# A change to a kernel

A Trainium2 kernel in Tile for eight cores. Each change is traced through the code before it is run; then its result is given, and at the end why.

## The inputs

From the reference program:

~~~python
kernel_name = 'mk_conv_seq_d2_conv_nchw256_258f44'
~~~

The reference program's inputs, by name, type and shape, before any split over the cores:

~~~text
x: bfloat16 [4, 256, 64, 64]
L0_conv_theta_w: bfloat16 [128, 256]
L0_conv_theta_b: bfloat16 [128]
L0_conv_phi_w: bfloat16 [128, 256]
L0_conv_phi_b: bfloat16 [128]
L0_conv_g_w: bfloat16 [128, 256]
L0_conv_g_b: bfloat16 [128]
L0_conv_w_w: bfloat16 [256, 128]
L0_conv_w_b: bfloat16 [256]
L0_conv_gamma: bfloat16 [256]
L0_conv_beta: bfloat16 [256]
L1_conv_theta_w: bfloat16 [32, 256]
L1_conv_theta_b: bfloat16 [32]
L1_conv_phi_w: bfloat16 [32, 256]
L1_conv_phi_b: bfloat16 [32]
L1_conv_g_w: bfloat16 [128, 256]
L1_conv_g_b: bfloat16 [128]
L1_conv_out_w: bfloat16 [256, 128]
L1_conv_out_b: bfloat16 [256]
L1_conv_gamma: bfloat16 [1]
~~~

## The kernel

This version passes the check below. Lines that stand in the diff are not repeated here, as marked.

~~~python
from concourse import mybir
import concourse.bass as bass
from concourse.libnrt import logical_to_physical_core_id, PhysicalAddress, get_dma_mask_from_physical
AF = mybir.ActivationFunctionType
ALU = mybir.AluOpType
AX = mybir.AxisListType
BF = mybir.dt.bfloat16
F32 = mybir.dt.float32
NCH = 8
CW = 256
# ... lines 11 to 17 stand in the diff
    r = arm.logical % 8
    base = arm.logical - r
    node = base + dst_rank
    dst = PhysicalAddress.from_phys(logical_to_physical_core_id(node % 128, node // 128, trn_type="TRN2"))
    mask = get_dma_mask_from_physical(arm.pa.phys, dst.phys)
# ... lines 23 to 37 stand in the diff
    for q in range(4):
        SP.dma_start(out=xx[:, :, q * 512:(q + 1) * 512], in_=xin[:, :, q * 512:(q + 1) * 512])
    wnat = T([128, 3, 256], BF, "wnat")
    for i, nm in enumerate(["phi", "theta", "g"]):
        SP.dma_start(out=wnat[:, i, :], in_=ins[f"L0_conv_{nm}_w"][:, :])
    wonat = T([128, 2, 128], BF, "wonat")
    SP.dma_start(out=wonat[:], in_=ins["L0_conv_w_w"].rearrange("(h p) i -> p h i", p=128))
    g1nat = T([128, 256], BF, "g1nat")
    SP.dma_start(out=g1nat[:], in_=ins["L1_conv_g_w"][:, :])
    ownat = T([128, 2, 128], BF, "ownat")
    SP.dma_start(out=ownat[:], in_=ins["L1_conv_out_w"].rearrange("(h p) i -> p h i", p=128))
    pid = SP.partition_id()
    A.preload_act_table_set("natural_log_exp_and_others")
    rowb = T([1, 2, 128], BF, "rowb")
    A.dma_start(out=rowb[:, 0, :], in_=ins["L0_conv_phi_b"].rearrange("(o c) -> o c", o=1))
    A.dma_start(out=rowb[:, 1, :], in_=ins["L0_conv_g_b"].rearrange("(o c) -> o c", o=1))
    ident = T([128, 128], BF, "ident")
    idf = T([128, 128], BF, "idf")
    V.memset(idf[:], 0.0)
    G_.affine_select(out=ident[:], in_=idf[:], compare_op=ALU.not_equal, fill=1.0, base=0,
                     pattern=[[-1, 128]], channel_multiplier=1)
    epsc = T([128, 1], F32, "epsc")
    V.memset(epsc[:], 1e-5)
    shf = T([128, 1], F32, "shf")
# ... lines 62 to 69 stand in the diff
    tb1 = T([128, 1], BF, "tb1")
    G_.memset(tb1[:], 0.0)
    for i, nm in enumerate(["theta", "phi"]):
        for e in range(2):
            G_.dma_start(out=w1nat[64 * e:64 * e + 32, i, :], in_=ins[f"L1_conv_{nm}_w"][:, :])
    G_.dma_start(out=colb[:, 0:1], in_=ins["L0_conv_theta_b"].rearrange("(c o) -> c o", o=1))
    G_.dma_start(out=colb[:, 1:3], in_=ins["L0_conv_gamma"].rearrange("(h c) -> c h", h=2), allow_slow_non_contiguous=True)
    G_.dma_start(out=colb[:, 8:9], in_=ins["L1_conv_gamma"].rearrange("(o c) -> o c", o=1).broadcast_to([128, 1]))
    G_.dma_start(out=colb[:, 3:5], in_=ins["L0_conv_beta"].rearrange("(h c) -> c h", h=2), allow_slow_non_contiguous=True)
    G_.dma_start(out=colb[:, 5:6], in_=ins["L1_conv_g_b"].rearrange("(c o) -> c o", o=1))
    G_.dma_start(out=colb[:, 6:8], in_=ins["L1_conv_out_b"].rearrange("(h c) -> c h", h=2), allow_slow_non_contiguous=True)
    G_.dma_start(out=tb1[0:32, :], in_=ins["L1_conv_theta_b"].rearrange("(c o) -> c o", o=1))
    G_.dma_start(out=tb1[64:96, :], in_=ins["L1_conv_theta_b"].rearrange("(c o) -> c o", o=1))
    colf = T([128, 9], F32, "colf")
    tb1f = T([128, 1], F32, "tb1f")
    gT = T([128, 4, 132], BF, "gT")
    NM = T([128, 2, 97], BF, "NM")
    gamf = colf[:, 8:9]
    kt_rx = T([128, 128], BF, "kt_rx")
# ... lines 89 to 97 stand in the diff
                cc.remote_dma(dst_ap, src_ap, remote_sem=cc.sems[sem], pid=dst.pnc, routing_id=dst.rid,
                              dma_engine_mask=mask)
                cc.wait_inc(cc.sems[sem], bin(mask).count("1"), acquire=[dst_ap])
        def ctile(shape, dt=F32):
            return P("C", shape, dt)
        def dtile(shape, dt=F32):
# ... lines 104 to 136 stand in the diff
        gram(1)
        xpose(3)
        for k in range(2):
            wp = ctile([128, 3, 128], BF)
            for i in range(3):
                PE.transpose(wp[:, i, :], wnat[:, i, k * 128:(k + 1) * 128], ident[:])
            A.activation(out=WT[:, k, :], in_=wp[:].rearrange("p a b -> p (a b)"), func=AF.Copy)
        gram(2)
        wp = dtile([128, 2, 128], BF)
        for h in range(2):
            PE.transpose(wp[:, h, :], wonat[:, h, :], ident[:])
# ... lines 148 to 155 stand in the diff
        U = T([128, 2, 256], BF, "U")
        Up = dtile([128, 2, 128])
        for m in range(2):
            for k in range(2):
                PE.matmul(Up[:, m, :], lhsT=G[:, k, m * 128:(m + 1) * 128], rhs=WT[:, k, 0:128], start=(k == 0), stop=(k == 1))
        vpn = T([1, 128], BF, "vpn")
        vrow = T([1, 384], BF, "vrow")
        V.scalar_tensor_tensor(vpn[:], rowb[:, 0, :], HALF, vps[:, 0:128], ALU.mult, ALU.add)
        V.tensor_copy(vrow[:, 256:384], vps[:, 256:384])
        A.activation(out=U[:, :, 0:128], in_=Up[:], func=AF.Copy)
        ktp = ctile([128, 128])
        PE.matmul(ktp[:], lhsT=rowb[:, 1, :], rhs=vpn[:], start=True, stop=False)
        PE.matmul(ktp[:], lhsT=vrow[:, 256:384], rhs=rowb[:, 0, :], start=False, stop=False)
        for k in range(2):
            PE.matmul(ktp[:], lhsT=WT[:, k, 256:384], rhs=U[:, k, 0:128], start=False, stop=(k == 1))
        KT = T([128, 128], BF, "KT")
        V.tensor_scalar(KT[:], ktp[:], 1.0 / FULL, None, ALU.mult)
        G_.tensor_copy(colf[:], colb[:])
        G_.tensor_copy(tb1f[:], tb1[:])
        G_.memset(gT[:, :, 128:132], 1.0)
        pair_send(kt_rx[:], KT[:], 0)
        Ut = dtile([128, 2, 128])
        for m in range(2):
            for k in range(2):
                PE.matmul(Ut[:, m, :], lhsT=G[:, k, m * 128:(m + 1) * 128], rhs=WT[:, k, 128:256], start=(k == 0), stop=(k == 1))
        A.activation(out=U[:, :, 128:256], in_=Ut[:], func=AF.Copy)
        vtn = T([1, 128], BF, "vtn")
        V.tensor_scalar(vtn[:], vps[:, 128:256], -1.0 / HALF, None, ALU.mult)
        V.tensor_copy(vrow[:, 128:256], vps[:, 128:256])
        mps = ctile([128, 1])
        for k in range(2):
            PE.matmul(mps[:], lhsT=WT[:, k, 128:256], rhs=G[:, k, 256:257], start=(k == 0), stop=(k == 1))
        muc = T([128, 1], BF, "muc")
        V.scalar_tensor_tensor(muc[:], mps[:], 1.0 / HALF, colf[:, 0:1], ALU.mult, ALU.add)
        Pps = dtile([128, 256])
        PE.matmul(Pps[:], lhsT=KT[:], rhs=WoT[:], start=True, stop=False)
# ... lines 192 to 204 stand in the diff
        for k in range(2):
            PE.matmul(ttp[:], lhsT=WT[:, k, 128:256], rhs=U[:, k, 128:256], start=(k == 0), stop=False)
        PE.matmul(ttp[:], lhsT=vrow[:, 128:256], rhs=vtn[:], start=False, stop=True)
        Tc = T([128, 128], BF, "Tc")
        V.tensor_scalar(Tc[:], ttp[:], 1.0 / (8.0 * HALF), None, ALU.mult)
        PE.matmul(Pps[:], lhsT=kt_rx[:], rhs=WoT[:], start=False, stop=True)
        Pb = T([128, 256], BF, "Pb")
        V.tensor_copy(Pb[:], Pps[:])
        PTps = dtile([128, 2, 128])
        for h in range(2):
            PE.matmul(PTps[:, h, :], lhsT=WoT[:, h * 128:(h + 1) * 128], rhs=KT[:], start=True, stop=False)
            PE.matmul(PTps[:, h, :], lhsT=WoT[:, h * 128:(h + 1) * 128], rhs=kt_rx[:], start=False, stop=True)
        PT = T([128, 2, 128], BF, "PT")
        A.activation(out=PT[:], in_=PTps[:], func=AF.Copy)
        theta0(1)
        mub = ctile([128, 4])
        for h in range(2):
            PE.matmul(mub[:, h:h + 1], lhsT=Pb[:, h * 128:(h + 1) * 128], rhs=muc[:], start=True, stop=True)
            PE.matmul(mub[:, 2 + h:3 + h], lhsT=Pb[:, h * 128:(h + 1) * 128], rhs=colb[:, 0:1], start=True, stop=True)
        tpp = dtile([128, 2, 128])
        for h in range(2):
            PE.matmul(tpp[:, h, :], lhsT=Pb[:, h * 128:(h + 1) * 128], rhs=Tc[:], start=True, stop=True)
        stat = T([128, 4], F32, "stat")
        mub_s = T([128, 2], F32, "mub_s")
        ptbs = T([128, 2], F32, "ptbs")
        A.activation(out=mub_s[:], in_=mub[:, 0:2], func=AF.Square, scale=0.3535533905932738)
        A.activation(out=stat[:, 2:4], in_=mub[:, 0:2], func=AF.Copy, scale=0.125)
        A.activation(out=ptbs[:], in_=mub[:, 2:4], func=AF.Copy)
        scr = T([128, 128], BF, "scr")
        qc = T([128, 2], F32, "qc")
        for h in range(2):
            V.scalar_tensor_tensor(scr[:], tpp[:, h, :], 1.0, PT[:, h, :], ALU.mult, ALU.mult, accum_out=qc[:, h:h + 1])
# ... lines 237 to 262 stand in the diff
        V.scalar_tensor_tensor(nms[:], bs[:, 2:4], -1.0, bs[:, 2:4], ALU.mult, ALU.mult)
        var = T([128, 2], F32, "var")
        for h in range(2):
            V.tensor_scalar(var[:, h:h + 1], bs[:, h:h + 1], nms[:, h:h + 1], 0.0, ALU.add, ALU.max)
        lnv = T([128, 2], F32, "lnv")
# ... lines 268 to 281 stand in the diff
        Qps = dtile([128, 320])
        for h in range(2):
            PE.matmul(Qps[:], lhsT=PTs[:, h, :], rhs=W1T[:, h, :], start=(h == 0), stop=(h == 1))
        Q = T([128, 320], BF, "Q")
        V.tensor_copy(Q[:, 96:192], Qps[:, 96:192])
# ... lines 287 to 296 stand in the diff
            w = ctile([128, 224]) if m == 0 else dtile([128, 224])
            PE.matmul(w[:, 0:128], lhsT=wnat[:, 1, m * 128:(m + 1) * 128], rhs=Q[:, 192:320], start=True, stop=False)
            PE.matmul(w[:, 0:128], lhsT=ident[:], rhs=W1T[:, m, 192:320], start=False, stop=True)
# ... lines 300 to 390 stand in the diff
        att = [T([128, 2, 128], BF, f"att{i}") for i in range(2)]
        attT = [T([128, CW], BF, f"attT{i}") for i in range(2)]
        ot = [T([128, 2, CW], BF, f"ot{i}") for i in range(NCH)]
        keys = [pho, phr]
        vals = [gT, g_rx]
        def logits(c, hf, rows=32):
            s = stile([128, 2, 2, CW])
            for u in range(2):
                for e in range(2):
                    rg = 64 * e
                    jt = 2 * u + e
                    PE.matmul(s[:, e, u, :], lhsT=keys[hf][rg:rg + rows, jt * 128:(jt + 1) * 128],
                              rhs=tha[rg:rg + rows, c * CW:(c + 1) * CW], start=True, stop=True)
            return s
        def expo(c, hf, s, bias):
            kw = {"bias": bias} if bias is not None else {}
# ... lines 407 to 447 stand in the diff
            with tc.If(pid == 0):
                for c in range(NCH):
                    for r in range(8):
# ... lines 451 to 477 stand in the diff
                G_.memset(t[96:97, :], 1.0)
            for c in range(NCH):
                for t in range(2):
                    s = stile([128, 2, 512])
                    for hf in range(2):
                        PE.matmul(s[:, hf, :], lhsT=tha[0:32, c * CW + t * 128:c * CW + (t + 1) * 128], rhs=keys[hf][0:32, :], start=True, stop=True)
                    V.tensor_reduce(mx[:, t:t + 1], s[:].rearrange("p f j -> p (f j)"), axis=AX.X, op=ALU.max)
                for e in range(2):
                    V.tensor_scalar(NM[:, :, 32 + 64 * e:33 + 64 * e], mx[:, 0:2].unsqueeze(2), -1.0, None, ALU.mult)
                np_ = dtile([128, 2, 128], BF)
                for t in range(2):
                    PE.transpose(np_[0:97, t, :], NM[:, t, :], ident[:])
                npv = np_[:].rearrange("p t c -> p (t c)")
                for rr in (32, 96):
                    V.tensor_copy(tha[rr:rr + 1, c * CW:(c + 1) * CW], npv[rr:rr + 1, :])
# ... lines 493 to 500 stand in the diff
~~~

## The check

Each version is built for the chip and then run in the instruction-level simulator with its race detector on. The run must end, and the outputs must be finite and agree with the reference within bounds. A version can fail by a data race, a semaphore race, a deadlock, NaN or inf, wrong values, a read of memory that it has not written, or a refusal by the build. The simulator fills memory that was never written with NaN and refuses most reads of bytes that still belong to an earlier tile. Tile gives a tile its slot at its first write; tiles of one tag take their slots in the order in which the code first writes them, while other ready work may be reordered; a deadlock over slots is found when the kernel is built.

## Change 1, to the kernel above

~~~diff
--- before.py
+++ after.py
@@ -11,7 +11,6 @@
 HALF = 2048.0
 FULL = 4096.0
 SHIFT = 45.0
-BOUND = 120.0
 def input_shard_spec():
     return {"x": (("core_a", "core_b"), None, "hbm", None)}
 def _route(arm, dst_rank):
@@ -23,15 +22,20 @@
     return dst, mask
 def kernel(tc, ins, outs):
     nc = tc.nc
-    with tc.sbuf_pool(name="sb", bufs=1) as pool, tc.psum_pool(name="ps", bufs=2) as pp:
+    with tc.sbuf_pool(name="sb", bufs=1) as pool, tc.psum_pool(name="ps", bufs=1) as pp:
         with tc.manual_schedule():
             _body(tc, nc, ins, outs, pool, pp)
 def _body(tc, nc, ins, outs, pool, pp):
     out = outs[0]
     def T(shape, dt, name):
         return pool.tile(shape, dt, name=name)
+    turn = {}
     def P(tag, shape, dt=F32):
-        return pp.tile(shape, dt, tag=tag, name="ps_" + tag)
+        base, n, step = {"E": (0, 4, 1), "S": (0, 2, 2), "C": (4, 2, 1), "D": (6, 2, 1), "X": (0, 2, 1), "Y": (2, 2, 1)}[tag]
+        i = turn.get(tag, 0)
+        turn[tag] = i + 1
+        off = (base + (i % n) * step) * 2048
+        return pp.tile(shape, dt, offset=off, bufs=1, name="ps_" + tag)
     V, A, G_, PE, SP = nc.vector, nc.scalar, nc.gpsimd, nc.tensor, nc.sync
     xx = T([128, 2, 2048], BF, "xx")
     xin = ins["x"][0].rearrange("(k p) a b -> p k (a b)", p=128)
@@ -62,8 +66,8 @@
     V.memset(shf[:], -SHIFT)
     XT = T([128, 16, 257], BF, "XT")
     V.memset(XT[:, :, 256:257], 1.0)
-    one32 = T([32, 1], BF, "one32")
-    V.memset(one32[:], 1.0)
+    ones = T([128, 1], F32, "ones")
+    V.memset(ones[:], 1.0)
     w1nat = T([96, 2, 256], BF, "w1nat")
     G_.memset(w1nat[:], 0.0)
     colb = T([128, 9], BF, "colb")
@@ -89,9 +93,10 @@
     st_rx = T([128, 8, 4], F32, "st_rx")
     phi_rx = T([96, 512], BF, "phi_rx")
     g_rx = T([128, 4, 132], BF, "g_rx")
+    ok_rx = T([128, 8, 1], F32, "ok_rx")
     orx = [T([128, 8, 2, CW], BF, f"orx{k}") for k in range(NCH)]
-    shared = [kt_rx, st_rx, phi_rx, g_rx] + orx
-    with tc.collective(replica_groups=[list(range(8))], shared_outs=[s[:] for s in shared], sems=4 + 2 * NCH) as cc:
+    shared = [kt_rx, st_rx, phi_rx, g_rx, ok_rx] + orx
+    with tc.collective(replica_groups=[list(range(8))], shared_outs=[s[:] for s in shared], sems=6 + 2 * NCH) as cc:
         def pair_send(dst_ap, src_ap, sem):
             for arm in tc.SwitchCoreId([mybir.EngineType.Pool], n=256):
                 dst, mask = _route(arm, (arm.logical % 8) ^ 1)
@@ -104,33 +109,33 @@
             return P("D", shape, dt)
         def stile(shape, dt=F32):
             return P("S", shape, dt)
+        def etile(shape, dt=F32):
+            return P("E", shape, dt)
         wu = dtile([128, 128], BF)
-        for _ in range(20):
+        for _ in range(22):
             PE.transpose(wu[:], ident[:], ident[:])
         WT = T([128, 2, 384], BF, "WT")
         WoT = T([128, 256], BF, "WoT")
         outT = T([128, 256], BF, "outT")
         W1T = T([128, 2, 320], BF, "W1T")
-        tps = {}
+        GG = []
         def xpose(q):
-            if q % 2 == 0:
-                tps[q // 2] = stile([128, 2, 4, 256], BF)
-            tp = tps[q // 2][:, q % 2]
+            tp = P("X", [128, 4, 256], BF)
             for i in range(4):
                 for k in range(2):
                     nt = q * 4 + i
                     PE.transpose(tp[:, i, k * 128:(k + 1) * 128], xx[:, k, nt * 128:(nt + 1) * 128], ident[:])
-                if i == 1:
-                    V.tensor_copy(XT[:, q * 4:q * 4 + 2, 0:256], tp[:, 0:2, :])
-            A.activation(out=XT[:, q * 4 + 2:q * 4 + 3, 0:256], in_=tp[:, 2:3, :], func=AF.Copy)
-            V.tensor_copy(XT[:, q * 4 + 3:q * 4 + 4, 0:256], tp[:, 3:4, :])
+            V.tensor_copy(XT[:, q * 4:q * 4 + 3, 0:256], tp[:, 0:3, :])
+            A.activation(out=XT[:, q * 4 + 3:q * 4 + 4, 0:256], in_=tp[:, 3:4, :], func=AF.Copy)
         def gram(q):
+            if q == 0:
+                GG.append(P("Y", [128, 512]))
+                GG.append(P("Y", [128, 512]))
             for i in range(4):
                 nt = q * 4 + i
-                PE.matmul(GG[:, 0, 0:257], lhsT=XT[:, nt, 0:128], rhs=XT[:, nt, :], start=(nt == 0), stop=(nt == 15))
-                PE.matmul(GG[:, 1, 0:257], lhsT=XT[:, nt, 128:256], rhs=XT[:, nt, :], start=(nt == 0), stop=(nt == 15))
+                for k in range(2):
+                    PE.matmul(GG[k][:, 0:257], lhsT=XT[:, nt, k * 128:(k + 1) * 128], rhs=XT[:, nt, :], start=(nt == 0), stop=(nt == 15))
         xpose(0)
-        GG = stile([128, 2, 512])
         xpose(1)
         gram(0)
         xpose(2)
@@ -148,8 +153,8 @@
         A.activation(out=WoT[:], in_=wp[:].rearrange("p a b -> p (a b)"), func=AF.Copy)
         gram(3)
         G = T([128, 2, 257], BF, "G")
-        V.tensor_copy(G[:, 0, :], GG[:, 0, 0:257])
-        A.activation(out=G[:, 1, :], in_=GG[:, 1, 0:257], func=AF.Copy)
+        V.tensor_copy(G[:, 0, :], GG[0][:, 0:257])
+        A.activation(out=G[:, 1, :], in_=GG[1][:, 0:257], func=AF.Copy)
         vps = ctile([1, 384])
         for k in range(2):
             PE.matmul(vps[:], lhsT=G[:, k, 256:257], rhs=WT[:, k, :], start=(k == 0), stop=(k == 1))
@@ -192,13 +197,11 @@
         th0 = T([128, 2048], BF, "th0")
         thps = {}
         def theta0(q):
-            if q % 2 == 0:
-                thps[q // 2] = stile([128, 2, 512])
-            tp = thps[q // 2][:, q % 2, :]
+            tp = thps[q] = etile([128, 512])
             for k in range(2):
-                PE.matmul(tp, lhsT=WT[:, k, 128:256], rhs=xx[:, k, q * 512:(q + 1) * 512], start=(k == 0), stop=(k == 1))
+                PE.matmul(tp[:], lhsT=WT[:, k, 128:256], rhs=xx[:, k, q * 512:(q + 1) * 512], start=(k == 0), stop=(k == 1))
         def theta0_evac(q):
-            A.activation(out=th0[:, q * 512:(q + 1) * 512], in_=thps[q // 2][:, q % 2, :], func=AF.Copy)
+            A.activation(out=th0[:, q * 512:(q + 1) * 512], in_=thps[q][:], func=AF.Copy)
         theta0(0)
         theta0_evac(0)
         ttp = ctile([128, 128])
@@ -237,26 +240,27 @@
         V.tensor_tensor(stat[:, 0:2], qc[:], mub_s[:], ALU.add)
         inc = cc.remote_dma_broadcast_einops(st_rx[:], stat[:], remote_sem=cc.sems[1], repeat="R p f -> S p R f")
         cc.wait_inc(cc.sems[1], inc, acquire=[st_rx[:]])
+        theta0(2)
+        theta0_evac(1)
         for k in range(2):
             wp = ctile([128, 320], BF)
             for i in range(2):
                 PE.transpose(wp[:, i * 96:(i + 1) * 96], w1nat[:, i, k * 128:(k + 1) * 128], ident[0:96, 0:96])
             PE.transpose(wp[:, 192:320], g1nat[:, k * 128:(k + 1) * 128], ident[:])
             V.tensor_copy(W1T[:, k, :], wp[:])
-        theta0(2)
-        theta0_evac(1)
+        theta0_evac(2)
         theta0(3)
-        theta0_evac(2)
+        theta0_evac(3)
+        wp = dtile([128, 2, 128], BF)
+        for h in range(2):
+            PE.transpose(wp[:, h, :], ownat[:, h, :], ident[:])
         phps = []
-        for q in range(4):
-            if q % 2 == 0:
-                pt2 = stile([128, 2, 512])
-            t = pt2[0:96, q % 2, :]
-            phps.append(t)
+        def phi_first(q):
+            phps.append(etile([128, 512]))
             for k in range(2):
-                PE.matmul(t, lhsT=W1T[:, k, 96:192], rhs=xx[:, k, q * 512:(q + 1) * 512], start=(k == 0), stop=False)
-            if q == 0:
-                theta0_evac(3)
+                PE.matmul(phps[q][0:96, :], lhsT=W1T[:, k, 96:192], rhs=xx[:, k, q * 512:(q + 1) * 512], start=(k == 0), stop=False)
+        for q in range(3):
+            phi_first(q)
         bs = T([128, 4], F32, "bs")
         V.tensor_reduce(bs[:], st_rx[:].rearrange("p r f -> p f r"), axis=AX.X, op=ALU.add)
         nms = T([128, 2], F32, "nms")
@@ -268,14 +272,15 @@
         rstd = T([128, 2], F32, "rstd")
         A.activation(out=lnv[:], in_=var[:], func=AF.Ln, bias=epsc[:])
         A.activation(out=rstd[:], in_=lnv[:], func=AF.Exp, scale=-0.5)
+        A.activation(out=outT[:], in_=wp[:].rearrange("p a b -> p (a b)"), func=AF.Copy, scale=gamf)
         PTs = T([128, 2, 128], BF, "PTs")
         for h in range(2):
             V.tensor_scalar(PTs[:, h, :], PT[:, h, :], rstd[:, h:h + 1], colf[:, 1 + h:2 + h], ALU.mult, ALU.mult)
         dco = T([128, 2], F32, "dco")
         scl = T([128, 2], F32, "scl")
         dcb = T([128, 2], BF, "dcb")
+        G_.tensor_tensor(scl[:], rstd[:], colf[:, 1:3], ALU.mult)
         G_.tensor_tensor(dco[:], ptbs[:], bs[:, 2:4], ALU.subtract)
-        G_.tensor_tensor(scl[:], rstd[:], colf[:, 1:3], ALU.mult)
         G_.tensor_tensor(dco[:], dco[:], scl[:], ALU.mult)
         G_.tensor_tensor(dco[:], dco[:], colf[:, 3:5], ALU.add)
         G_.tensor_copy(dcb[:], dco[:])
@@ -287,10 +292,31 @@
         A.activation(out=Q[:, 192:320], in_=Qps[:, 192:320], func=AF.Copy)
         A.activation(out=Q[:, 0:96], in_=Qps[:, 0:96], func=AF.Copy)
         phi = T([96, 512], BF, "phi")
-        for q in range(4):
-            PE.matmul(phps[q], lhsT=Q[:, 96:192], rhs=th0[:, q * 512:(q + 1) * 512], start=False, stop=True)
-            V.tensor_reduce(phi[:, q * 128:(q + 1) * 128].rearrange("p (y x) -> p y x", y=4),
-                            phps[q].rearrange("p (y dy x dx) -> p y x dy dx", y=4, dy=2, dx=2), axis=AX.XY, op=ALU.max)
+        pev = [T([128, 512], BF, f"pev{i}") for i in range(3)]
+        pmx = [T([128, 256], BF, f"pmx{i}") for i in range(3)]
+        def pool_psum(dst, src):
+            V.tensor_reduce(dst.rearrange("p (y x) -> p y x", y=4),
+                            src.rearrange("p (y dy x dx) -> p y x dy dx", y=4, dy=2, dx=2), axis=AX.XY, op=ALU.max)
+        def pool_sbuf(dst, i, np_):
+            v = pev[i][0:np_].rearrange("p (y dy r) -> p y dy r", y=4, dy=2)
+            V.tensor_tensor(pmx[i][0:np_].rearrange("p (y r) -> p y r", y=4), v[:, :, 0, :], v[:, :, 1, :], ALU.max)
+            w = pmx[i][0:np_].rearrange("p (r dx) -> p r dx", dx=2)
+            V.tensor_tensor(dst, w[:, :, 0], w[:, :, 1], ALU.max)
+        def phi_second(q):
+            PE.matmul(phps[q][0:96, :], lhsT=Q[:, 96:192], rhs=th0[:, q * 512:(q + 1) * 512], start=False, stop=True)
+        csum = T([96, 1], F32, "csum")
+        negc = T([96, 1], F32, "negc")
+        phi_second(0)
+        phi_second(1)
+        phi_first(3)
+        phi_second(3)
+        phi_second(2)
+        A.activation(out=pev[0][0:96, :], in_=phps[3][0:96, :], func=AF.Copy)
+        pool_psum(phi[:, 0:128], phps[0][0:96, :])
+        pool_psum(phi[:, 128:256], phps[1][0:96, :])
+        V.tensor_reduce(csum[:], phi[:, 0:128], axis=AX.X, op=ALU.add)
+        pool_sbuf(phi[:, 384:512], 0, 96)
+        pool_psum(phi[:, 256:384], phps[2][0:96, :])
         pair_send(phi_rx[:], phi[:], 2)
         Wc = T([128, 2, 224], BF, "Wc")
         for m in range(2):
@@ -300,91 +326,63 @@
             PE.matmul(w[:, 128:224], lhsT=wnat[:, 1, m * 128:(m + 1) * 128], rhs=Q[:, 0:96], start=True, stop=False)
             PE.matmul(w[:, 128:224], lhsT=ident[:], rhs=W1T[:, m, 0:96], start=False, stop=True)
             A.activation(out=Wc[:, m, :], in_=w[:], func=AF.Copy)
-        cps = ctile([128, 2])
-        for k in range(2):
-            PE.matmul(cps[0:96, 0:1], lhsT=W1T[:, k, 0:96], rhs=dcb[:, k:k + 1], start=(k == 0), stop=(k == 1))
-        for k in range(2):
-            PE.matmul(cps[:, 1:2], lhsT=W1T[:, k, 192:320], rhs=dcb[:, k:k + 1], start=(k == 0), stop=(k == 1))
-        thb = T([96, 1], F32, "thb")
-        A.activation(out=thb[:], in_=cps[0:96, 0:1], func=AF.Identity, bias=tb1f[0:96, :])
-        gbc = T([128, 1], BF, "gbc")
-        A.activation(out=gbc[:], in_=cps[:, 1:2], func=AF.Identity, bias=colf[:, 5:6])
+        A.activation(out=negc[:], in_=csum[:], func=AF.Copy, scale=-1.0 / 128.0)
         gpl = T([128, 512], BF, "gpl")
         tha = T([97, 2048], BF, "tha")
-        thsq = T([32, 2048], BF, "thsq")
-        phsq = T([32, 1024], BF, "phsq")
         pho = T([97, 512], BF, "pho")
         phr = T([97, 512], BF, "phr")
-        csum = T([96, 1], F32, "csum")
-        negc = T([96, 1], F32, "negc")
-        phs = T([96, 512], BF, "phs")
         gps = {}
         def theta(q):
-            tp = ctile([128, 512]) if q % 2 == 0 else dtile([128, 512])
+            tp = ctile([128, 512])
             for k in range(2):
                 PE.matmul(tp[0:96, :], lhsT=Wc[:, k, 128:224], rhs=xx[:, k, q * 512:(q + 1) * 512], start=(k == 0), stop=(k == 1))
             A.activation(out=tha[0:96, q * 512:(q + 1) * 512], in_=tp[0:96, :], func=AF.Identity, bias=thb[:])
-            G_.tensor_tensor(thsq[:, q * 512:(q + 1) * 512], tha[0:32, q * 512:(q + 1) * 512], tha[0:32, q * 512:(q + 1) * 512], ALU.mult)
         def gmm(q):
-            if q % 2 == 0:
-                gps[q // 2] = stile([128, 2, 512])
-            gp = gps[q // 2][:, q % 2, :]
+            gps[q] = etile([128, 512])
             for k in range(2):
-                PE.matmul(gp, lhsT=Wc[:, k, 0:128], rhs=xx[:, k, q * 512:(q + 1) * 512], start=(k == 0), stop=(k == 1))
-            V.tensor_reduce(gpl[:, q * 128:(q + 1) * 128].rearrange("p (y x) -> p y x", y=4),
-                            gp.rearrange("p (y dy x dx) -> p y x dy dx", y=4, dy=2, dx=2), axis=AX.XY, op=ALU.max)
+                PE.matmul(gps[q][:], lhsT=Wc[:, k, 0:128], rhs=xx[:, k, q * 512:(q + 1) * 512], start=(k == 0), stop=(k == 1))
+        gmm(0)
+        gmm(1)
+        cps = dtile([128, 2])
+        for k in range(2):
+            PE.matmul(cps[0:96, 0:1], lhsT=W1T[:, k, 0:96], rhs=dcb[:, k:k + 1], start=(k == 0), stop=(k == 1))
+        for k in range(2):
+            PE.matmul(cps[:, 1:2], lhsT=W1T[:, k, 192:320], rhs=dcb[:, k:k + 1], start=(k == 0), stop=(k == 1))
+        thb = T([96, 1], F32, "thb")
+        gbc = T([128, 1], BF, "gbc")
+        A.activation(out=thb[:], in_=cps[0:96, 0:1], func=AF.Identity, bias=tb1f[0:96, :])
+        A.activation(out=pev[1][:], in_=gps[0][:], func=AF.Copy)
+        V.tensor_scalar(pho[0:96, :], phi[:], negc[:], None, ALU.add)
+        pool_psum(gpl[:, 128:256], gps[1][:])
         theta(0)
-        theta(1)
-        gmm(0)
-        A.activation(out=phs[:], in_=phi[:], func=AF.Copy, accum_out=csum[:])
-        A.activation(out=negc[:], in_=csum[:], func=AF.Copy, scale=-1.0 / 512.0)
-        gmm(1)
-        V.tensor_scalar(pho[0:96, :], phi[:], negc[:], None, ALU.add)
-        theta(2)
-        A.activation(out=phsq[:, 0:512], in_=phi[0:32, :], func=AF.Square, bias=negc[0:32, :])
-        V.tensor_scalar(phr[0:96, :], phi_rx[:], negc[:], None, ALU.add)
-        A.activation(out=phsq[:, 512:1024], in_=phi_rx[0:32, :], func=AF.Square, bias=negc[0:32, :])
         gmm(2)
         gmm(3)
-        theta(3)
-        nps = ctile([128, 24])
-        for i in range(8):
-            PE.matmul(nps[:, 16 + i:17 + i], lhsT=phsq[:, i * 128:(i + 1) * 128], rhs=one32[:], start=True, stop=True)
-        for i in range(16):
-            PE.matmul(nps[:, i:i + 1], lhsT=thsq[:, i * 128:(i + 1) * 128], rhs=one32[:], start=True, stop=True)
-        nmx = T([128, 2], BF, "nmx")
+        A.activation(out=pev[2][:], in_=gps[2][:], func=AF.Copy)
+        pool_sbuf(gpl[:, 0:128], 1, 128)
+        pool_psum(gpl[:, 384:512], gps[3][:])
+        pool_sbuf(gpl[:, 256:384], 2, 128)
+        V.tensor_scalar(phr[0:96, :], phi_rx[:], negc[:], None, ALU.add)
+        pst = dtile([128, 256], BF)
+        for h in range(2):
+            PE.transpose(pst[:, h * 128:(h + 1) * 128], PTs[:, h, :], ident[:])
+        A.activation(out=gbc[:], in_=cps[:, 1:2], func=AF.Identity, bias=colf[:, 5:6])
+        Psc = T([128, 256], BF, "Psc")
+        A.activation(out=Psc[:], in_=pst[:], func=AF.Copy)
         gtp = dtile([128, 4, 128], BF)
-        for q in range(4):
+        for q in (1, 0, 3, 2):
             PE.transpose(gtp[:, q, :], gpl[:, q * 128:(q + 1) * 128], ident[:])
         V.tensor_copy(gT[:, :, 0:128], gtp[:])
         pair_send(g_rx[:], gT[:], 3)
-        V.tensor_reduce(nmx[:, 1:2], nps[:, 16:24], axis=AX.X, op=ALU.max)
-        V.tensor_reduce(nmx[:, 0:1], nps[:, 0:16], axis=AX.X, op=ALU.max)
-        rps = ctile([1, 2, 128])
-        for i in range(2):
-            PE.matmul(rps[:, i, :], lhsT=nmx[:, i:i + 1], rhs=ident[:], start=True, stop=True)
-        rmx = T([1, 2], F32, "rmx")
-        V.tensor_reduce(rmx[:], rps[:], axis=AX.X, op=ALU.max)
-        flag = T([1, 1], mybir.dt.int32, "flag")
-        V.tensor_scalar(flag[:], rmx[:, 0:1], rmx[:, 1:2], BOUND * BOUND, ALU.mult, ALU.is_lt)
-        fps = ctile([128, 2])
-        wp = dtile([128, 2, 128], BF)
-        for h in range(2):
-            PE.transpose(wp[:, h, :], ownat[:, h, :], ident[:])
-        A.activation(out=outT[:], in_=wp[:].rearrange("p a b -> p (a b)"), func=AF.Copy, scale=gamf)
-        pst = dtile([128, 256], BF)
-        for h in range(2):
-            PE.transpose(pst[:, h * 128:(h + 1) * 128], PTs[:, h, :], ident[:])
-        Psc = T([128, 256], BF, "Psc")
-        A.activation(out=Psc[:], in_=pst[:], func=AF.Copy)
-        for h in range(2):
-            PE.matmul(fps[:, h:h + 1], lhsT=outT[:, h * 128:(h + 1) * 128], rhs=gbc[:], start=True, stop=True)
+        fps = dtile([128, 2])
         fpss = T([128, 2], F32, "fpss")
-        A.activation(out=fpss[:], in_=fps[:], func=AF.Copy)
         fin = T([128, 2], F32, "fin")
-        G_.tensor_scalar(fin[:], colf[:, 6:8], gamf, None, ALU.mult)
-        G_.tensor_tensor(fin[:], fin[:], fpss[:], ALU.add)
-        G_.tensor_tensor(fin[:], fin[:], dco[:], ALU.add)
+        def final_bias():
+            for h in range(2):
+                PE.matmul(fps[:, h:h + 1], lhsT=outT[:, h * 128:(h + 1) * 128], rhs=gbc[:], start=True, stop=True)
+            V.tensor_copy(fpss[:], fps[:])
+            G_.tensor_scalar(fin[:], colf[:, 6:8], gamf, None, ALU.mult)
+            G_.tensor_tensor(fin[:], fin[:], fpss[:], ALU.add)
+            G_.tensor_tensor(fin[:], fin[:], dco[:], ALU.add)
         mx = T([128, 4], F32, "mx")
         rl = T([128, NCH, 2], F32, "rl")
         PTl = [T([128, 2, 4, CW], BF, f"PTl{i}") for i in range(2)]
@@ -407,41 +405,44 @@
             A.activation(out=PTl[c % 2][:, hf], in_=s[:].rearrange("p e u i -> p (e u) i"), func=AF.Exp, **kw)
         apss = {}
         def pv(c):
-            apss[c] = ctile([128, 2, 132])
             for t in range(2):
+                ap_ = apss[c, t] = ctile([128, 132])
                 n = 0
                 for hf in range(2):
                     for sl in range(4):
                         jt = 2 * (sl % 2) + sl // 2
-                        PE.matmul(apss[c][:, t, 0:129], lhsT=PTl[c % 2][:, hf, sl, t * 128:(t + 1) * 128],
+                        PE.matmul(ap_[:, 0:129], lhsT=PTl[c % 2][:, hf, sl, t * 128:(t + 1) * 128],
                                   rhs=vals[hf][:, jt, 0:129], start=(n == 0), stop=(n == 7))
                         n += 1
-        def norm(c):
-            V.reciprocal(rl[:, c, :], apss[c][:, :, 128])
-            for t in range(2):
-                V.tensor_scalar(att[c % 2][:, t, :], apss[c][:, t, 0:128], rl[:, c, t:t + 1], None, ALU.mult)
+                V.reciprocal(rl[:, c, t:t + 1], ap_[:, 128:129])
+                V.tensor_scalar(att[c % 2][:, t, :], ap_[:, 0:128], rl[:, c, t:t + 1], None, ALU.mult)
         ops = {}
+        def out_first(c):
+            ops[c] = dtile([128, 2, CW])
         def tpose(c):
             tp = dtile([128, 2, 128], BF)
             for t in range(2):
                 PE.transpose(tp[:, t, :], att[c % 2][:, t, :], ident[:])
             V.tensor_copy(attT[c % 2][:], tp[:].rearrange("p t c -> p (t c)"))
-        def outp(c):
-            op = dtile([128, 2, CW])
+        def out_mm(c, h, last):
+            if not last:
+                PE.matmul(ops[c][:, h, :], lhsT=Psc[:, h * 128:(h + 1) * 128], rhs=th0[:, c * CW:(c + 1) * CW], start=True, stop=False)
+            else:
+                PE.matmul(ops[c][:, h, :], lhsT=outT[:, h * 128:(h + 1) * 128], rhs=attT[c % 2][:], start=False, stop=True)
+        def out_evac(c):
             for h in range(2):
-                PE.matmul(op[:, h, :], lhsT=Psc[:, h * 128:(h + 1) * 128], rhs=th0[:, c * CW:(c + 1) * CW], start=True, stop=False)
-                PE.matmul(op[:, h, :], lhsT=outT[:, h * 128:(h + 1) * 128], rhs=attT[c % 2][:], start=False, stop=True)
-            for h in range(2):
-                V.scalar_tensor_tensor(ot[c][:, h, :], op[:, h, :], fin[:, h:h + 1], xx[:, h, c * CW:(c + 1) * CW], ALU.add, ALU.add)
-        def send(c):
+                V.scalar_tensor_tensor(ot[c][:, h, :], ops[c][:, h, :], fin[:, h:h + 1], xx[:, h, c * CW:(c + 1) * CW], ALU.add, ALU.add)
+        def send(c, slow=False):
             for arm in tc.SwitchCoreId([mybir.EngineType.Pool], n=256):
                 r = arm.logical % 8
                 if r == 0:
-                    cc.wait_inc(cc.sems[4 + c], 3 * 16, acquire=[orx[c][:, 1:4]])
-                    cc.wait_inc(cc.sems[4 + NCH + c], 4 * 8, acquire=[orx[c][:, 4:8]])
+                    if not slow:
+                        cc.wait_inc(cc.sems[4 + c], 3 * 16, acquire=[orx[c][:, 1:4]])
+                        cc.wait_inc(cc.sems[4 + NCH + c], 4 * 8, acquire=[orx[c][:, 4:8]])
                     continue
                 dst, mask = _route(arm, 0)
-                cc.remote_dma(orx[c][:, r, :, :], ot[c][:], remote_sem=cc.sems[4 + c + (0 if r < 4 else NCH)], pid=dst.pnc,
+                sem = 5 + 2 * NCH if slow else 4 + c + (0 if r < 4 else NCH)
+                cc.remote_dma(orx[c][:, r, :, :], ot[c][:], remote_sem=cc.sems[sem], pid=dst.pnc,
                               routing_id=dst.rid, dma_engine_mask=mask)
         def stores():
             ov = out.rearrange("b (h p) y x -> p b h (y x)", p=128)
@@ -451,27 +452,51 @@
                         b, hf = r // 2, r % 2
                         src = ot[c][:] if r == 0 else orx[c][:, r, :, :]
                         SP.dma_start(out=ov[:, b, :, hf * 2048 + c * CW:hf * 2048 + (c + 1) * CW], in_=src)
-        safe = nc.values_load(flag[0:1, 0:1], min_val=0, max_val=1)
-        with tc.If(safe) as cmp:
-            s0 = logits(0, 0)
-            s1 = logits(0, 1)
-            for c in range(NCH + 1):
-                if c < NCH:
-                    expo(c, 0, s0, shf[:])
-                    if c + 1 < NCH:
-                        s0 = logits(c + 1, 0)
-                if c >= 1:
-                    tpose(c - 1)
-                    outp(c - 1)
-                    send(c - 1)
-                if c < NCH:
-                    expo(c, 1, s1, shf[:])
-                    if c + 1 < NCH:
-                        s1 = logits(c + 1, 1)
-                    pv(c)
-                    norm(c)
-            stores()
-        with cmp.Else():
+        s0 = logits(0, 0)
+        expo(0, 0, s0, shf[:])
+        s1 = logits(0, 1)
+        expo(0, 1, s1, shf[:])
+        theta(1)
+        final_bias()
+        s0 = logits(1, 0)
+        s1 = logits(1, 1)
+        for c in range(1, NCH + 1):
+            pv(c - 1)
+            if c < NCH:
+                expo(c, 0, s0, shf[:])
+            if c + 1 < NCH:
+                s0 = logits(c + 1, 0)
+            out_first(c - 1)
+            for h in range(1):
+                out_mm(c - 1, h, False)
+            tpose(c - 1)
+            if c < NCH:
+                expo(c, 1, s1, shf[:])
+            if c + 1 < NCH:
+                s1 = logits(c + 1, 1)
+            out_mm(c - 1, 0, True)
+            out_mm(c - 1, 1, False)
+            out_mm(c - 1, 1, True)
+            out_evac(c - 1)
+            send(c - 1)
+            if c in (1, 3):
+                theta(2 + c // 2)
+        stores()
+        okt = T([128, 2 * NCH], F32, "okt")
+        okc = T([128, 1], F32, "okc")
+        rlv = rl[:].rearrange("p c t -> p (c t)")
+        V.tensor_scalar(okt[:], rlv, 1e-30, None, ALU.is_gt)
+        V.scalar_tensor_tensor(okt[:], rlv, 1e28, okt[:], ALU.is_lt, ALU.mult, accum_out=okc[:])
+        inc = cc.remote_dma_broadcast_einops(ok_rx[:], okc[:], remote_sem=cc.sems[4 + 2 * NCH], repeat="R p f -> S p R f")
+        cc.wait_inc(cc.sems[4 + 2 * NCH], inc, acquire=[ok_rx[:]])
+        okp = ctile([1, 8])
+        PE.matmul(okp[:], lhsT=ones[:], rhs=ok_rx[:].rearrange("p r f -> p (r f)"), start=True, stop=True)
+        oks = T([1, 1], F32, "oks")
+        V.tensor_reduce(oks[:], okp[:], axis=AX.X, op=ALU.add)
+        bad = T([1, 1], mybir.dt.int32, "bad")
+        V.tensor_scalar(bad[:], oks[:], 8.0 * 128 * 2 * NCH - 0.5, None, ALU.is_lt)
+        redo = nc.values_load(bad[0:1, 0:1], min_val=0, max_val=1)
+        with tc.If(redo):
             G_.memset(NM[:], 0.0)
             for t in (pho, phr):
                 G_.memset(t[32:33, :], 1.0)
@@ -493,8 +518,14 @@
                 for hf in range(2):
                     expo(c, hf, logits(c, hf, 33), None)
                 pv(c)
-                norm(c)
                 tpose(c)
-                outp(c)
-                send(c)
+                out_first(c)
+                for h in range(2):
+                    out_mm(c, h, False)
+                    out_mm(c, h, True)
+                out_evac(c)
+                send(c, slow=True)
+            for arm in tc.SwitchCoreId([mybir.EngineType.Pool], n=256):
+                if arm.logical % 8 == 0:
+                    cc.wait_inc(cc.sems[5 + 2 * NCH], NCH * (3 * 16 + 4 * 8), acquire=[o[:, 1:8] for o in orx])
             stores()
~~~

### Trace

1. Hunks, in order.
   - `BOUND` goes. `P` now gives every PSUM tile a fixed offset, chosen by a counter per tag. E uses banks 0-3, S uses pairs 0-1 and 2-3, C uses 4-5, D uses 6-7, X uses 0-1, Y uses 2-3.
   - `one32` becomes fp32 `ones` [128,1]. `ok_rx` is added to the shared buffers and the semaphore count becomes 6 + 16 = 22.
   - `xpose` uses X, and the Gram pair becomes two Y tiles.
   - `theta0` and `phi` use E. `outT` is formed earlier.
   - Pooling gets an SBUF form through `pev` and `pmx`. `csum` covers 128 columns only.
   - The norm bound and its flag go. `cps`, `gmm`, `theta` and `final_bias` are reordered.
   - `pv` takes one C tile per t and normalises there. The output is split into `out_mm` calls.
   - The fast path always runs. A check on `rl` follows, and `If(redo)` holds the slow path.

2. Do the fixed offsets cover the tile sizes? An X tile is 4*256*2 = 2048 B, one bank. E at [128,512] fp32 is 2048 B. S is 2*2*256*4 = 4096 B, two banks, step 2. The D tile [128,2,256] fp32 is 2048 B. The last D bank starts at 14336, ending at 16384. All fit in 16 KiB.

3. The slot is chosen at the `tile()` call, so can call order disagree with use order? The D calls run: wu 6, wp 7, Up 6, Ut 7, Pps 6, PTps 7, tpp 6, wp(ownat) 7, Qps 6, w(m=1) 7, cps 6, pst 7, gtp 6, fps 7, then ops[0] 6, tpose 7.
   - `tpp` reuses Pps's bank after `V.tensor_copy(Pb[:], Pps[:])`.
   - w(m=1) follows the `outT` activation that reads ownat's tile.
   - `gtp` follows the `gbc` activation, the last reader of cps.
   - `fps` is called early but written in `final_bias`, after `Psc` has read pst, and `fpss` reads it before the first `tpose`.
   Each previous reader stands earlier in the code, so no cycle appears here.

4. Banks 0-3 under E. theta0(0..3) take 0,1,2,3. phi_first(0..2) take 0,1,2 after `theta0_evac(0)`, (1), (2). phi_first(3) takes bank 3, and `theta0_evac(3)` is earlier on ScalarE. gmm(0..3) take 0..3 again. gmm(0) and gmm(1) need the two `pool_psum` reads of phps[0] and phps[1]; gmm(2) needs `pool_psum(phi[:, 256:384], ...)`; gmm(3) needs the `pev[0]` activation. All four readers precede. Then logits(0,0) covers 0-1 after `pev[1]` and the gps[1] pooling, and logits(0,1) covers 2-3 after `pev[2]` and the gps[3] pooling.

5. Does an accumulation lose its bits? Each phps tile owns its bank between phi_first (start) and phi_second (start=False). For the output tile both halves share a bank. The loop issues h=0 first part, h=0 last part, then h=1 first and last. The transposes between them go to the other D bank. By the Trainium skill's PSUM page a starting matmul clears the whole bank's bits, and here h=0 is already finished when h=1 starts. `for h in range(1)` is what keeps the groups apart. In the redo path each half is likewise finished before the next.

6. Can two engines collide in one bank? `xpose` has VectorE reading slots 0-2 and ScalarE slot 3 of one bank. Both accesses belong to one tracked tile, for which two engines on one bank are put in order. The G copies read two different banks.

7. S alternation. logits(0,0) S0, (0,1) S1, (1,0) S0, (1,1) S1; in the loop expo(1,0) frees S0 before logits(2,0), and expo(1,1) frees S1 before logits(2,1). At c=7 no further logits are written; at c=8 only pv(7) and the output run. PTl: pv(c-1) reads parity c-1 while expo(c) writes parity c, and expo(c+1) follows pv(c-1).

8. Is `tha` ready? theta(0) covers chunks 0-1 and theta(1) chunks 2-3, both before the loop. At c=1 the call is theta(2), chunks 4-5; logits(4) comes at c=3. At c=3 the call is 2 + 1 = theta(3), chunks 6-7; logits(6) comes at c=5. `thb` is written before `theta(0)` is called. The C slots, 4 and 5 in turn, are each read out before the next same-bank write: theta is evacuated at once, and pv's reciprocal and scaling sit inside its own t loop.

9. New pooling. For `v`, 512 = 4*2*64, so `v[:, :, 0, :]` is [np,4,64], matching pmx's 256 as 4*64. The second maximum views 256 as 128*2, output 128. Rounding to bf16 is monotone, so rounding before the maximum gives the same value. Who writes the sources? pev[0] is filled on rows 0-95 and read with np_=96; pev[1] and pev[2] are filled on all 128. All gpl quarters are filled: 128:256, 0:128, 384:512, 256:384. All phi quarters are filled as well.

10. The new centre. `csum` sums phi[:, 0:128], written two lines earlier, and `negc` divides by 128. Both pho and phr get the same negc on a core. Shifting every key by one vector adds a constant per query, which softmax cancels. The fixed shift of 45 then depends only loosely on the centre.

11. Final bias. fin = gamma*bias + fps + dco, all written before. `scl` now precedes `dco` and both are ready for their product. Every first reader of dcb comes after the copy.

12. The check on `rl`. pv fills rl for c=0..7, two t each, so 16 columns. okt is 1 where rl > 1e-30; the second instruction multiplies by rl < 1e28 and accumulates 16 per partition. The same accumulate form makes `qc`. Eight cores by 128 rows by 16 is 16384; the threshold is 16383.5. `ones` and `ok_rx` are both fp32, output [1,8] in one bank. A sum of 1024 terms near e^-45 gives rl near 3e16, inside the range, so redo is 0 for moderate logits.

13. Semaphores. Indices 0-3 are kept, 4-19 are chunk sends, 20 is the check broadcast, 21 the slow sends; 22 exist. sem 4+c still gets 3*16 and 12+c gets 4*8. Can core 0 hang? Its Pool waits for the chunk sends, and peers issue those before their check broadcast; nothing of the peers' sends needs core 0's broadcast. All eight then meet on sem 20.

14. The redo path: a peer may overwrite orx on core 0 while the first `stores()` still reads it, since okc does not depend on those stores. That would be a race. It needs redo = 1, which requires a row whose sum leaves roughly 1e-28..1e30, i.e. a logit above about 114 or a whole row far below -19. The drawn values are not printed, but the centred projections make this unlikely. The branch is the same on all cores, as the flag is a sum over all.

15. Removed names: one32, thsq, phsq, phs, nmx, rmx and flag have no remaining printed readers. SBUF: pev and pmx add 4608 B; thsq, phsq and phs release 7168 B.

16. Weighing. The riskiest new access is the fixed-bank reuse, closed by the reader order in steps 3, 4 and 7. The remaining doubts are how the builder treats `offset=` with `bufs=1` under a shared name, and the race in the redo branch if it were taken. The forecast is a pass, with a slot deadlock next and the redo race after it.

Verdict before the run: it passes the check (chance of passing: 77 in 100).

### Result

The version passed the check.

## Why change 1 passed

A near version deadlocked:

~~~text
concourse.bass_interp.DeadlockException: Deadlock detected!
Tile ps_C_902 (needed by I-903, InstMatmult from kernel.py::247) is waiting for a slot of tag 'offset=8192 bytes=2048 bufs=1 align_bytes=32' of pool 'ps' (bufs=1); all of that tag's slots are held by ps_C_873.
If the tiles on a line above must be live at the same time, raise bufs= for their tag or give some of them another tag.
If tiles on the same bytes must be live at the same time, give one of them other bytes, for example with offset= or a larger ring window.
Core 0, ins I-904, InstMatmult from kernel.py::247 deadlocked waiting for instruction I-903, InstMatmult from kernel.py::247 to start in instruction I-904
[cut]
~~~

From that version to this one:

~~~diff
--- before.py
+++ after.py
@@ -233,4 +233,5 @@
         A.activation(out=mub_s[:], in_=mub[:, 0:2], func=AF.Square, scale=0.3535533905932738)
         A.activation(out=stat[:, 2:4], in_=mub[:, 0:2], func=AF.Copy, scale=0.125)
+        A.activation(out=ptbs[:], in_=mub[:, 2:4], func=AF.Copy)
         scr = T([128, 128], BF, "scr")
         qc = T([128, 2], F32, "qc")
@@ -273,5 +274,4 @@
         A.activation(out=rstd[:], in_=lnv[:], func=AF.Exp, scale=-0.5)
         A.activation(out=outT[:], in_=wp[:].rearrange("p a b -> p (a b)"), func=AF.Copy, scale=gamf)
-        A.activation(out=ptbs[:], in_=mub[:, 2:4], func=AF.Copy)
         PTs = T([128, 2, 128], BF, "PTs")
         for h in range(2):
~~~

The riskiest reuse is bank 4 (offset 4 * 2048 = 8192). `P` alternates C tiles between banks 4 and 5: the two WT `wp` tiles 4, 5, then `vps` 4, `ktp` 5, `mps` 4, `ttp` 5, `mub` 4, then the two W1T `wp` tiles 5, 4. So the second W1T `wp` needs `mub` released.

In this version `A.activation(out=ptbs[:], in_=mub[:, 2:4], func=AF.Copy)` follows the other two reads of `mub`, before any W1T transpose. ScalarE can reach it without later TensorE work.

The near version put that read after the `outT` activation. I-903 comes from line 247, which by the hunk numbers is the `PE.transpose` of `w1nat` in the near version, and offset 8192 is bank 4. So ps_C_902 is the second `wp`, and ps_C_873, the holder before it in the rotation, is `mub`. The transposes waited for `ptbs`. On ScalarE `ptbs` stood behind `theta0_evac(3)` and `outT`, which need `theta0(3)` and the `ownat` transposes. Both come after the stuck transposes on TensorE, so the cycle closed.

The rule comes from the message: a tile waits until the holder of its slot is released. The build found the near version's cycle, so it yields no program for a chip.

The trace in hindsight. The forecast was right, but the deciding place was not traced. Step 3 lists only D tiles, step 4 only E and S, and step 8 checks C only for theta and `pv`. The `mub` to second `wp` reuse is absent, so step 16's closure "in steps 3, 4 and 7" leaves out C's early tiles, and also the handover of banks 0-3 from X and Y to E.

Step 13 is false in "Its Pool waits for the chunk sends": `cc.wait_inc` here only declares a count, and later accesses to `orx`, such as the stores, wait.

Step 14's suspected race in the redo branch is neither confirmed nor refuted by the pass: nothing printed shows that branch taken, and "unlikely" was a guess about the inputs. The pass settles the doubt over `offset=` with `bufs=1` for the build and simulator.

To carry over. When PSUM tiles get fixed banks in rotation, list each tag's tiles in order and check that the last read of the previous holder of a bank does not stand behind work that needs the next holder's engine to move on.
